# A change to a kernel

A Trainium2 kernel in raw Bass. Each change is traced through the code before it is run; then its result is given, and at the end why.

## The inputs

The reference program's inputs, by name, type and shape:

~~~text
L0_attn_a_inputs_q: float32 [8, 512, 256]
L0_attn_a_Wq: float32 [256, 256]
L0_attn_a_bq: float32 [256]
L0_attn_a_Wk: float32 [256, 256]
L0_attn_a_bk: float32 [256]
L0_attn_a_Wv: float32 [256, 256]
L0_attn_a_bv: float32 [256]
L0_attn_a_Wo: float32 [256, 256]
L0_attn_a_bo: float32 [256]
L0_attn_b_in_proj_w: float32 [1024, 256]
L0_attn_b_conv_w: float32 [512, 512, 4]
L0_attn_b_conv_b: float32 [512]
L0_attn_b_dt_w: float32 [512, 512]
L0_attn_b_dt_b: float32 [512]
L0_attn_b_A_log: float32 [512, 16]
L0_attn_b_D: float32 [512]
L0_attn_b_B_w: float32 [16, 512]
L0_attn_b_C_w: float32 [16, 512]
L0_attn_b_out_w: float32 [256, 512]
L0_ffn_Wr: float32 [256, 8]
L0_ffn_br: float32 [8]
L0_ffn_W1: float32 [8, 256, 512]
L0_ffn_b1: float32 [8, 512]
L0_ffn_W2: float32 [8, 512, 256]
L0_ffn_b2: float32 [8, 256]
~~~

## The kernel

This version passes the check below. Parts that the changes do not touch are left out, as marked.

~~~python
from contextlib import ExitStack
import concourse.bass as bass
from concourse import mybir
P = 128
BATCH, SEQ, D = 8, 512, 256
TOK = BATCH * SEQ
NCH = TOK // P
CPB = SEQ // P
KD = D // P
HEAD = 16
HPT = P // HEAD
E, HID = 8, 512
KH = HID // P
DI, NS, TAPS = 512, 16, 4
KI = DI // P
TILES = NCH + E - 1
# ... lines 17 to 19 left out
PAD = TAPS - 1
HALF = SEQ // 2
TURN_OF = ((0, 0), (0, 1), (1, 1), (1, 0))
PARTS, BOTH_END = 3 * len(TURN_OF), len(TURN_OF) - 1
LN_EPS, NORM_EPS = 1e-5, 1e-6
F32 = mybir.dt.float32
F32R = mybir.dt.float32r
I32 = mybir.dt.int32
U32 = mybir.dt.uint32
ALU = mybir.AluOpType
ACT = mybir.ActivationFunctionType
# ... lines 31 to 66 stand in the diff
DT_FIRST = (2, 3, 4, 5)
TAP_BANK = (7, 1, 0, 1, 0, 1, 0, 1)
AT_BANKS = ((6, 0, 3), (7, 3, 3), (1, 6, 2))
RING, WR = 4, 4
EARLY = 8
FEED_ORDER = (tuple(range(BATCH)), (4, 5, 0, 1, 2, 3, 6, 7))
FEED_PAIR = ([((0, 4), (5, 2), (1, 3))[i % 3] for i in range(BATCH)], [(0, 1)] * BATCH)
FEED_AT = (2, 10, 18, 26, 34, 42, 53)
BACK_AT = (1, 2, 5, 6)
# ... lines 76 to 78 left out
Z_LAST, Y_LAST, OUT_LAST = (7, 4, 7, 4), (5, 0, 1, 7), (2, 3, 6, 4)
def h_buffers():
    free, use = [0.0] * 7, []
    for b in range(BATCH):
        for n in range(NS):
            start = SLOTS * b + KI * n
            i = min(range(7), key=lambda j: (free[j] > start, free[j]))
            free[i] = start + 14.0 if n >= 2 else SLOTS * (b + 1) + (16.0, 18.0)[n]
            use.append(i)
# ... lines 88 to 91 left out
V_TOK, V_PMAX, NV = 0, 1, 2
ROW = D + 2
RUN = NCH + 1
# ... lines 95 to 101 left out
C_LANE = C_TOK + NCH
C_ALL = C_LANE + P
def build(nc, T):
    with ExitStack() as ctx:
        sems = {}
        def S(name):
            if name not in sems:
                sems[name] = ctx.enter_context(nc.semaphore(name))
            return sems[name]
        def sb(name, shape, dt=F32):
            return ctx.enter_context(nc.sbuf_tensor(name, shape, dt))
        x = sb("x", [P, NCH, D])
        vals = sb("vals", [P, NCH, NV])
        scales = sb("scales", [P, NCH, 2])
        mean, rstd, pmax = scales[:, :, 0], scales[:, :, 1], vals[:, :, V_PMAX]
        cst = sb("cst", [P, C_ALL])
        stats = sb("stats", [P, NCH, 6])
        nw = [sb(f"nw{i}", [P, NCH]) for i in range(4)]
# ... lines 120 to 123 left out
        tapw = sb("tapw", [P, TAPS, KD, DI])
        zw = sb("zw", [P, KD, DI])
# ... lines 126 to 139 left out
        arena = sb("arena", [P, AR])
# ... lines 141 to 160 left out
        a_xt = s.take(KD * SEQ).rearrange("p (k t) -> p k t", k=KD)
        a_eq = s.take(KD * SEQ).rearrange("p (k t) -> p k t", k=KD)
        a_rq = s.take(KD * SEQ).rearrange("p (k t) -> p k t", k=KD)
        a_qf = s.take(KD * SEQ).rearrange("p (k t) -> p k t", k=KD)
# ... lines 165 to 170 left out
        a_ot = s.take(KD * SEQ).rearrange("p (k t) -> p k t", k=KD)
# ... lines 172 to 176 left out
        f_xt = [s.take(KD * SEQ).rearrange("p (k t) -> p k t", k=KD) for _ in range(2)]
        router = s.at
        r_lg, r_eq, r_ex, r_oh, r_pm = [s.take(NCH * E) for _ in range(5)]
        r_cum = s.take(E * RUN)
        r_mx, r_se, r_m2, r_pf = [s.take(NCH) for _ in range(4)]
        r_tl, r_te, r_tc = [s.take(E) for _ in range(3)]
        r_cmp2, r_te40, r_hi, r_ge, r_col = s.take(COLS * E), s.take(COLS), s.take(NCH), s.take(NCH * COLS), s.take(COLS)
# ... lines 184 to 194 left out
        assert s.at <= router + 5 * NCH * E, s.at
        s = Space(AR - 2 * KI * DI - KI * D - 3 * HID)
        t_ht = [s.take(HID).rearrange("p (k t) -> p k t", k=KH) for _ in range(2)]
        t_y = [s.take(D) for _ in range(2)]
        s = Space(AR - 2 * KI * DI - KI * D)
        cw = [s.take(KI * DI).rearrange("p (k n) -> p k n", k=KI) for _ in range(2)]
        ipw = s.take(KI * D).rearrange("p (k n) -> p k n", k=KI)
        s = Space(0)
        u_raw = [s.take(KI * SEQ) for _ in range(2)]
        m_u = [u.rearrange("p (k t) -> p k t", k=KI) for u in u_raw]
# ... lines 205 to 210 stand in the diff
        m_h = [s.take(KI * SEQ).rearrange("p (k t) -> p k t", k=KI) for _ in range(5)]
        m_h += [x[:, c:c + 2 * CPB, :].rearrange("p c d -> p (c d)").rearrange("p (k t) -> p k t", k=KI)
                for c in (RING * CPB, (RING + 2) * CPB)]
        def first_h(j):
            return m_h[j].rearrange("p k t -> p (k t)")
        xd_first = first_h(0)[:, 0:2 * KD * HALF].rearrange("p (s k t) -> p s k t", s=2, k=KD)
# ... lines 217 to 227 stand in the diff
        ps = [ctx.enter_context(nc.psum_tensor(f"ps{i}", [P, 512], F32)) for i in range(8)]
        xs = [nc.dram_tensor(f"rows{r}", (TOK + 1, ROW), F32, kind="Internal").ap() for r in range(2)]
        c_rows = [nc.dram_tensor(f"c_rows{i}", (NS, SEQ), F32, kind="Internal").ap() for i in range(2)]
# ... lines 231 to 237 stand in the diff
            return 16 * (LINKS * (i // NS) + (i % NS - 2) // 2 + 1)
        def z_bank(b, o):
            return ps[(Z_LAST if b == BATCH - 1 else Z_BANK)[o]]
        def tiles_done(r, par):
            return r * (TURNS + 1 - par)
        both_bank = ps[DT_FIRST[KI - 1]]
        def dt_bank(n, o):
            return ps[DT_BANK[o] if n else DT_FIRST[o]]
# ... lines 246 to 253 left out
        def _(sp):
# ... lines 255 to 261 left out
            for dst, name in ((zw, "zw"), (dtw, "dtw"), (bcw, "bcw"), (outw, "outw")):
# ... lines 263 to 272 left out
            def store_rows(r, b):
                at = kept(b) if r else b * CPB
                sp.dma_start(xs[r][b * SEQ:(b + 1) * SEQ, 0:D].rearrange("(c p) d -> p c d", p=P),
                             x[:, at:at + CPB, :]).then_inc(S(f"f{r}_rows"), 16)
            def scales_out(r):
                half = RING * SEQ
                sp.wait_ge(S("f_scales"), r + 1)
                for i in range(2):
                    lo = half * (i ^ r)
                    sp.dma_start(xs[r][lo:lo + half, D:ROW].rearrange("(c p) v -> p c v", p=P),
                                 scales[:, i * NCH // 2:(i + 1) * NCH // 2, :]).then_inc(S("scales_out"), 16)
# ... lines 284 to 300 left out
            send_tap(TAPS - 1)
            sp.wait_ge(S("f0_st0"), 16 * (TURNS + 1))
            sp.wait_ge(S("f0_st1"), 16 * TURNS)
            for b in range(BATCH):
                sp.dma_start(x[:, b * CPB:(b + 1) * CPB, :],
                             x_mid[b * SEQ:(b + 1) * SEQ].rearrange("(c p) d -> p c d", p=P))\
                    .then_inc(S(f"ld_mid{min(b, 1)}"), 16)
            def store_c(b):
                sp.wait_ge(S("m_bchi"), b + 1)
                sp.dma_start(c_rows[b % 2], m_bc[NS:2 * NS, :]).then_inc(S("m_cst"), 16)
            store_c(0)
            for b in range(BATCH):
                sp.wait_ge(S("m_cst"), 16 * (b + 1))
                for n in range(NS):
                    i = NS * b + n
                    if i >= RC:
                        sp.wait_ge(S("m_cp"), i - RC + 1)
                    sp.dma_start(m_c[i % RC], c_rows[b % 2][n].partition_broadcast(P)).then_inc(S(f"m_cl{i % RC}"), 16)
                    if n == C_STORE and b < BATCH - 1:
                        store_c(b + 1)
# ... lines 321 to 334 stand in the diff
                    if b == BATCH - 1 and n == NS - 2:
# ... lines 336 to 341 stand in the diff
                            sp.wait_ge(S("m_y0"), KI * (BATCH - 1))
                        sp.dma_start(staged[k], xs[1][k * SEQ:(k + 1) * SEQ, 0:D].rearrange("(c p) d -> p c d", p=P))\
                            .then_inc(S(f"ld_back{k // 2}"), 16)
            sp.wait_ge(S("m_xupd"), 2 * (BATCH - 1) + CPB)
            store_rows(1, BATCH - 1)
            load_ffn(sp, 1)
            scales_out(1)
            send_w1(1)
# ... lines 350 to 352 left out
        def _(g):
# ... lines 354 to 356 left out
            g.tensor_copy(vals[:, :, V_TOK], cst[:, C_TOK:C_TOK + NCH]).then_inc(S("tok"), 1)
            g.wait_ge(S("set"), 2)
            for r in range(2):
                g.dma_start(xs[r][TOK:TOK + 1], zero_row[0:1, :]).then_inc(S("row_zeroed"), 16)
# ... lines 361 to 368 left out
            def gather(r, j):
                g.indirect_dma_start(out=t_x[j % XB], out_offset=None, in_=xs[r],
                                     in_offset=bass.IndirectOffsetOnAxis(ap=idx[:, j:j + 1], axis=0))\
                    .then_inc(S(f"f_x{j % XB}"), 16)
            def send_tiles(r):
# ... lines 374 to 379 left out
                for j in range(TILES):
                    k, par = j // 2, j % 2
                    g.wait_ge(S(f"f{r}_y{par}"), k + 1)
                    g.indirect_dma_start(out=x_mid if r == 0 else T["out"].rearrange("b s d -> (b s) d"),
                                         out_offset=bass.IndirectOffsetOnAxis(ap=idx[:, j:j + 1], axis=0),
                                         in_=t_y[par], in_offset=None, bounds_check=TOK - 1,
                                         oob_is_err=False).then_inc(S(f"f{r}_st{par}"), 16)
                    if j + XB < TILES:
# ... lines 388 to 394 stand in the diff
                g.tensor_tensor(tap_sum[:, j], tapw[:, TAPS - 1 - 2 * j], tapw[:, TAPS - 2 - 2 * j], ALU.add)\
                    .then_inc(S("m_zero"), 1)
            g.wait_ge(S("m_xtc"), KD)
# ... lines 398 to 413 stand in the diff
                g.wait_ge(S("m_scan"), KI * (i + 1))
                g.wait_ge(S(f"m_cl{i % RC}"), 16 * (i // RC + 1))
                g.tensor_tensor(h, h, m_c[i % RC].unsqueeze(1).to_broadcast([P, KI, SEQ]), ALU.mult)\
                    .then_inc(S("m_cp"), 1)
            def add_on(i):
                first = i - i % NS + i % 2
                g.wait_ge(S("m_cp"), i + 1)
                if i - 2 > first:
                    g.wait_ge(S(f"m_chain{i % 2}"), chained(i - 2))
                g.dma_start(m_h[H[first]], m_h[H[i]], accum_op=ALU.add).then_inc(S(f"m_chain{i % 2}"), 16)
            for i in range(BATCH * NS - 1):
                c_product(i)
                if i % NS in NORM_AFTER and i // NS < BATCH - 2:
                    for c in range(CPB):
                        if i % NS == NORM_AFTER[c]:
# ... lines 429 to 431 left out
            for lo, at in ((0, RING * CPB), (RING * CPB, 0)):
                g.tensor_copy(vals[:, lo:lo + RING * CPB, V_TOK], cst[:, C_TOK + at:C_TOK + at + RING * CPB])\
# ... lines 434 to 436 left out
        def _(a):
# ... lines 438 to 447 left out
            def xt_copy(b):
# ... lines 449 to 451 left out
                for k in range(KD):
                    last = a.activation(a_xt[:, k, :], ps[k][:, :], ACT.Copy)
                last.then_inc(S("a_xt"), 1)
            def attention(b, before, more):
# ... lines 456 to 458 left out
                for k in range(KD):
                    a.activation(a_eq[:, k, :], ps[2 + k][:, :], ACT.Exp, bias=bq[:, k:k + 1])
                    last = a.activation(a_rq[:, k, :], ps[2 + k][:, :], ACT.Relu, bias=bq[:, k:k + 1])
# ... lines 462 to 470 left out
            def o_copy(b):
# ... lines 472 to 474 left out
                for k in range(KD):
                    last = a.activation(a_ot[:, k, :], ps[2 + k][:, :], ACT.Copy)
# ... lines 477 to 483 left out
            def x_copy(r, i, k):
# ... lines 485 to 490 left out
                copy = a.activation(x_turned[r][i][:, k, :], ps[FEED_PAIR[r][i][k]][:, :], ACT.Copy)
                if k == KD - 1:
                    copy.then_inc(S("f_xt"), 1)
            def raw_copy(r, i):
                if r and i == 0:
                    a.wait_ge(S("m_cst"), 16 * BATCH)
# ... lines 497 to 499 left out
                a.activation(lg_raw[r][:, at:at + CPB * E], ps[FEED_PAIR[r][i][0]][:, 0:CPB * E], ACT.Copy)\
# ... lines 501 to 513 left out
            def tap_copy(n):
                a.wait_ge(S("tap_mm"), n + 1)
                a.activation(tapw[:, n // KD, n % KD, :], ps[TAP_BANK[n]][:, :], ACT.Copy).then_inc(S("tapw"), 1)
            def feed(r):
                a.wait_ge(S("f_lg"), 2 * r + 1)
                a.activation(r_ex, r_lg, ACT.Exp).then_inc(S("f_ex"), 1)
                if r == 0:
# ... lines 521 to 525 left out
                    a.activation(a_neg[:, :, :], a_neg[:, :, :], ACT.Copy, scale=-0.5).then_inc(S("m_aexp"), 1)
                    a.activation(mvec[:, 1, :], mvec[:, 1, :], ACT.Copy, scale=0.5).then_inc(S("m_aexp"), 1)
                    tap_copy(3)
                def xt(par, n):
                    a.wait_ge(S(f"f{r}_tr{par}"), n + 1)
                    a.wait_ge(S(f"f{r}_ht{par}"), n)
                    a.activation(t_xt[par], ps[par][:, 0:KD * P].rearrange("p (k t) -> p k t", k=KD), ACT.Copy)\
                        .then_inc(S(f"f{r}_xt{par}"), 1)
                def relu(e, par, n):
                    a.wait_ge(S(f"f{r}_ht{par}"), n + 1)
                    a.wait_ge(S(f"f{r}_ymm{par}"), n)
                    for k in range(KH):
                        last = a.activation(t_ht[par][:, k, :], ps[4 + par][:, k * P:(k + 1) * P], ACT.Relu,
                                            bias=b1t[:, row(e), k:k + 1].rearrange("p a b -> p (a b)"))
# ... lines 540 to 545 left out
                xt(0, 0)
                xt(1, 0)
                relu(expert(0), 0, 0)
                def turn(i, more):
                    xt(0, i + 1)
                    relu(expert(2 * i + 1), 1, i)
                    if more:
                        xt(1, i + 1)
                    relu(expert(2 * i + 2), 0, i + 1)
                turn(0, True)
                with a.Fori(1, H - 1) as i:
                    turn(i, True)
                turn(H - 1, False)
            feed(0)
            for n in range(4, KD * TAPS):
                tap_copy(n)
            def m_norm(n, c):
# ... lines 563 to 582 stand in the diff
                    a.wait_ge(S("m_y0"), KI * (n - 2) + o + 1)
                a.activation(m_u[n % 2][:, o, :], ps[CONV_BANK[o]][:, :], ACT.Identity, bias=mvec[:, 0, o:o + 1])\
                    .then_inc(S("m_u"), 1)
            def m_both(o):
                a.wait_ge(S("m_bothmm"), o + 1)
                a.activation(m_u[0][:, o, 1::2], both_bank[:, o % 2 * HALF:(o % 2 + 1) * HALF], ACT.Identity,
                             bias=mvec[:, 0, o:o + 1]).then_inc(S("m_both"), 1)
            def m_bchi(n):
                a.wait_ge(S("m_bcmm"), n + 1)
                if n:
                    a.wait_ge(S("m_cst"), 16 * n)
                a.activation(m_bc[0:2 * NS, :], ps[BC_BANK][0:2 * NS, :], ACT.Copy).then_inc(S("m_bchi"), 1)
            def m_utevac(n, o):
                a.wait_ge(S("m_utr"), KI * n + o + 1)
                a.activation(m_wt[n % 2][:, :, o * P:(o + 1) * P],
                             ps[UT_BANK[o]][:, :].rearrange("p (c d) -> p c d", c=CPB), ACT.Copy)\
                    .then_inc(S("m_utc"), 1)
            def m_thevac(n, o):
                dt = dt_bank(n, o)[:, :]
                a.wait_ge(S("m_dmm"), KI * n + o + 1)
                a.activation(dt, dt, ACT.Tanh, bias=mvec[:, 1, o:o + 1], scale=0.5).then_inc(S("m_th"), 1)
            def m_zevac(b, o):
                a.wait_ge(S("m_zmm"), KI * b + o + 1)
                if b:
                    a.wait_ge(S("m_omm"), 2 * b)
                a.activation(m_sz[:, o, :], z_bank(b, o)[:, :], ACT.Tanh, scale=0.5).then_inc(S("m_zth"), 1)
            def m_skip(b, k):
                if k < 2:
                    a.wait_ge(S("m_sz"), KI * (b + 1))
                if k == 2:
                    a.wait_ge(S("m_xtc"), KD * min(b + 3, BATCH))
# ... lines 614 to 617 left out
                a.activation(ps[Y_BANK[k]][:, :], m_u[b % 2][:, k, :], ACT.Copy, scale=mvec[:, 2, k:k + 1])\
                    .then_inc(S("m_y0"), 1)
            def m_decay(g):
                b, n, k = g // SLOTS, g % SLOTS // KI, g % KI
# ... lines 622 to 627 left out
            def m_input(i, c):
# ... lines 629 to 634 left out
                a.activation(m_dbt[i % 2][:, c, :], m_wt[b % 2][:, c, :], ACT.Copy, bias=1e-6,
                             scale=m_bt[b % 2][:, c, n:n + 1]).then_inc(S("m_dbt"), 1)
            def m_pre(n, q):
                if q in UC_AT:
                    m_uevac(n, UC_AT.index(q))
                if q in UTC_AT:
                    m_utevac(n, UTC_AT.index(q))
                if q == BCC_AT:
                    m_bchi(n)
                if q in TH_AT:
                    m_thevac(n, TH_AT.index(q))
                if n < BATCH - 1 and q in XTC_AT:
                    m_xtcopy(n + 1, XTC_AT.index(q))
            a.wait_ge(S("m_zero"), 2)
            a.wait_ge(S("m_stat0"), 1)
# ... lines 650 to 664 left out
            for c in range(XN):
# ... lines 666 to 669 left out
            for c in range(XN, CPB):
# ... lines 671 to 675 left out
            for b in range(BATCH):
                for q in range(SLOTS):
                    g = SLOTS * b + q
                    if g + AHEAD < SLOTS * BATCH:
                        m_decay(g + AHEAD)
                    if g + KI < SLOTS * BATCH:
                        m_input(g // KI + 1, q % KI)
                    if b and q in SKIP_AT:
                        m_skip(b - 1, SKIP_AT.index(q))
# ... lines 685 to 693 left out
                    zth_at = ZTH_END if b == BATCH - 1 else ZTH_AT
# ... lines 695 to 702 left out
        def _(v):
# ... lines 704 to 712 left out
            def layer_norm_scales(lo=0, hi=NCH, done=0):
                me, m2e, mo, m2o = [stats[:, lo:hi, i] for i in (1, 2, 4, 5)]
                d, q, var, t = [w[:, lo:hi] for w in nw]
# ... lines 716 to 722 left out
                y = rstd[:, lo:hi]
# ... lines 724 to 733 left out
            def ln_apply(out, c):
                return v.tensor_scalar(out, x[:, row(c), :].rearrange("p a d -> p (a d)"), mean[:, row(c)],
                                       rstd[:, row(c)], ALU.subtract, ALU.mult)
# ... lines 737 to 805 left out
            def attention(b, before, more):
# ... lines 807 to 817 left out
                if not before:
                    first_stats(2 * CPB + EARLY, NCH, 2 * CPB)
# ... lines 820 to 839 left out
            def feed(r, updated, n_updated):
# ... lines 841 to 846 left out
                rank = ps[5][:, 0:NCH * E].rearrange(ec, e=E)
# ... lines 848 to 850 left out
                link(v.tensor_tensor(lg, lg_raw[r].rearrange(ce, e=E), rstd.unsqueeze(2).to_broadcast([P, NCH, E]), ALU.mult))
                link(v.tensor_tensor(lg, lg, br[:, :].unsqueeze(1).to_broadcast([P, NCH, E]), ALU.add))
                link(v.tensor_reduce(r_mx, lg, AX.X, ALU.max))
                top = r_mx.unsqueeze(2).to_broadcast([P, NCH, E])
                link(v.tensor_tensor(eq, lg, top, ALU.is_equal))
                v.tensor_tensor(lg, lg, top, ALU.subtract).then_inc(S("f_lg"), 1)
                link(v.tensor_tensor(eq, eq, cst[:, C_DESC:C_DESC + E].unsqueeze(1).to_broadcast([P, NCH, E]), ALU.mult))
                link(v.tensor_reduce(r_m2, eq, AX.X, ALU.max))
                v.tensor_tensor(r_oh.rearrange("p (e c) -> p c e", e=E), eq, r_m2.unsqueeze(2).to_broadcast([P, NCH, E]), ALU.is_equal)\
# ... lines 860 to 875 left out
                link(v.tensor_tensor(pm, rank, cum[:, :, 0:NCH], ALU.add))
# ... lines 877 to 884 left out
                for i in range(NCH // GROUP):
                    cs = slice(GROUP * i, GROUP * (i + 1))
                    if i >= 2:
                        v.wait_ge(S("f_inv"), NCH // GROUP * r + i - 1)
# ... lines 889 to 900 left out
                v.wait_ge(S("f_inv"), NCH // GROUP * (r + 1))
# ... lines 902 to 912 left out
                def bias(k, par):
# ... lines 914 to 929 left out
                for k in range(TURNS):
                    norm(k + 1, 0)
                    bias(k, 0)
# ... lines 933 to 935 left out
                    bias(k, 1)
                    result(k, 1)
                bias(TURNS, 0)
# ... lines 939 to 941 left out
            def shifts(lo, hi):
                v.scalar_tensor_tensor(out=nw[2][:, lo:hi], in0=mean[:, lo:hi], scalar=-1.0, in1=rstd[:, lo:hi],
                                       op0=ALU.mult, op1=ALU.mult).then_inc(S("m_stat0"), 1)
# ... lines 945 to 951 left out
            def m_join(o):
                v.wait_ge(S("m_both"), o + 1)
                v.wait_ge(S("m_umm"), o + 1)
                u = m_u[0][:, o, :].rearrange("p (t s) -> p t s", s=2)
                v.tensor_tensor(u, ps[CONV_BANK[o]][:, :].rearrange("p (s t) -> p t s", s=2),
# ... lines 957 to 960 left out
            def m_btcopy(n):
                v.wait_ge(S("m_btr"), n + 1)
# ... lines 963 to 970 left out
            def m_gate(b, o):
                v.wait_ge(S("m_zth"), KI * b + o + 1)
                v.scalar_tensor_tensor(out=m_sz[:, o, :], in0=m_sz[:, o, :], scalar=1.0,
                                       in1=z_bank(b, o)[:, :], op0=ALU.add, op1=ALU.mult).then_inc(S("m_sz"), 1)
# ... lines 975 to 982 left out
                y = ps[Y_BANK[k]][:, :]
                v.tensor_tensor(y, y, m_h[H[NS * b + 1]][:, k, :], ALU.add).then_inc(S("m_add1"), 1)
            def m_final(b, k):
                v.wait_ge(S("m_add1"), KI * b + k + 1)
                v.wait_ge(S("m_sz"), KI * b + k + 1)
                v.scalar_tensor_tensor(out=m_sz[:, k, :], in0=ps[Y_BANK[k]][:, :], scalar=0.5, in1=m_sz[:, k, :],
                                       op0=ALU.mult, op1=ALU.mult).then_inc(S("m_y"), 1)
            def m_update(b, h, bank):
# ... lines 991 to 998 stand in the diff
                v.wait_ge(S("m_xupd"), 2 * b + c // 2 + 1)
                v.bn_stats(out=stats[:, place(b) + c, :], in_=x[:, kept(b) + c, :]).then_inc(S("m_stat"), 1)
            def m_pre(n, q):
                if q in CLIP_AT:
                    m_clip(n, CLIP_AT.index(q))
                if q == BTC_AT:
                    m_btcopy(n)
                if q in WT_AT:
                    m_weigh(n, WT_AT.index(q))
            def m_scan(g, clip):
                b, n, k = g // SLOTS, g % SLOTS // KI, g % KI
# ... lines 1010 to 1022 left out
            def m_last_product(k):
                v.wait_ge(S("m_scan"), SLOTS * BATCH)
# ... lines 1025 to 1035 left out
            def m_last_add(k):
                v.wait_ge(S("m_y0"), KI * (BATCH - 1) + k + 1)
                v.tensor_tensor(ps[Y_LAST[k]][:, :], ps[Y_LAST[k]][:, :], m_h[H[NS * BATCH - 1]][:, k, :], ALU.add)\
                    .then_inc(S("m_add1"), 1)
            def m_last_final(k):
                v.wait_ge(S("m_add1"), KI * (BATCH - 1) + k + 1)
                v.wait_ge(S("m_sz"), KI * (BATCH - 1) + k + 1)
                v.scalar_tensor_tensor(out=m_sz[:, k, :], in0=ps[Y_LAST[k]][:, :], scalar=0.5, in1=m_sz[:, k, :],
                                       op0=ALU.mult, op1=ALU.mult).then_inc(S("m_y"), 1)
# ... lines 1045 to 1050 stand in the diff
                v.wait_ge(S("m_xupd"), 2 * (BATCH - 1) + c + 1)
                v.bn_stats(out=stats[:, place(BATCH - 1) + c, :], in_=x[:, kept(BATCH - 1) + c, :]).then_inc(S("m_stat"), 1)
            def m_close(b, q):
                for k in range(KI):
                    if q == ADD_AT[0][k]:
                        m_add_even(b, k)
                for k in range(KI):
                    if q == ADD_AT[1][k]:
                        m_add_odd(b, k)
# ... lines 1060 to 1062 left out
            def m_all(clip):
                for b in range(BATCH):
                    for q in range(SLOTS):
                        m_scan(SLOTS * b + q, clip)
# ... lines 1067 to 1070 left out
                        if b and q in UPDATE_AT:
                            m_update(b - 1, UPDATE_AT.index(q), OUT_BANK[UPDATE_AT.index(q)])
                        if b and q in STAT_AT:
                            m_stat(b - 1, STAT_AT.index(q))
                        gate_at = GATE_END if b == BATCH - 1 else GATE_AT
# ... lines 1076 to 1078 left out
            for c in range(CPB, NCH // 2):
                row_stats(c)
            m_join(0)
            for c in range(NCH // 2, NCH - 1):
                row_stats(c)
            link(row_stats(NCH - 1))
            m_join(1)
            layer_norm_scales(CPB, NCH)
            shifts(CPB, NCH)
# ... lines 1088 to 1126 left out
            feed(1, "m_stat", NCH)
        @block.tensor
        def _(t):
            def turned(bank, src, k, n):
                return t.transpose(bank, src[:, k * P:(k + 1) * P], ident)
            def a_turn(b):
# ... lines 1133 to 1135 left out
                for k in range(KD):
                    for c in range(CPB):
                        last = turned(ps[k][:, c * P:(c + 1) * P], a_xn[:, c, :], k, c)
# ... lines 1139 to 1173 left out
            def a_oturn(b, newest_q):
                t.wait_ge(S("a_o"), b + 1)
                t.wait_ge(S("a_eq"), newest_q + 1)
                for k in range(KD):
                    for c in range(CPB):
                        last = turned(ps[2 + k][:, c * P:(c + 1) * P], a_o[:, c, :], k, c)
# ... lines 1180 to 1202 left out
            t.wait_ge(S("set"), 2)
            attention(0, False, True)
            with t.Fori(1, BATCH - 1) as b:
                attention(b, True, True)
            attention(BATCH - 1, True, False)
            def x_turn(r, i):
                b = FEED_ORDER[r][i]
                if r == 0:
                    t.wait_ge(S("a_xadd"), b + 1)
# ... lines 1212 to 1219 stand in the diff
                        t.wait_ge(S("m_wt"), KI * BATCH)
                    elif i < IN_LAST:
                        t.wait_ge(S("f_raw"), BATCH + i)
                    else:
                        t.wait_ge(S("m_scan"), SLOTS * BATCH)
                for c in range(CPB):
# ... lines 1226 to 1232 stand in the diff
                t.wait_ge(S("f_xt"), BATCH * r + i + 1)
                for c in range(CPB):
                    for k in range(KD):
                        last = t.matmul(ps[FEED_PAIR[r][i][0]][:, c * E:(c + 1) * E], x_turned[r][i][:, k, c * P:(c + 1) * P],
                                        wr[:, k, :], start=(k == 0), stop=(k == KD - 1))
                last.then_inc(S("f_lgmm"), 1)
            def tap_part(n, c):
                k, d = n // KD, n % KD
                if c == 0:
# ... lines 1242 to 1244 left out
                    if n >= 2:
                        t.wait_ge(S("tapw"), n - 1)
                mm = t.matmul(ps[TAP_BANK[n]][:, :], ipw[:, c, d * P:(d + 1) * P], cw[k % 2][:, c, :],
                              start=(c == 0), stop=(c == KI - 1))
                if c == KI - 1:
                    mm.then_inc(S("tap_mm"), 1)
# ... lines 1251 to 1276 left out
            def feed(r):
# ... lines 1278 to 1285 left out
                t.matmul(ps[5][:, 0:NCH * E], tri, r_oh, start=True, stop=True).then_inc(S("by_ones"), 1)
# ... lines 1287 to 1290 left out
                for i in range(NCH // GROUP):
                    t.wait_ge(S("f_hot"), NCH // GROUP * r + i + 1)
                    for c in range(GROUP):
                        last = t.matmul(ps[4][:, 0:NV * COLS], r_lo[i % 2][:, c, :],
                                        r_val[i % 2][:, c].rearrange("p v j -> p (v j)"),
                                        start=(i == 0 and c == 0), stop=(i == NCH // GROUP - 1 and c == GROUP - 1))
# ... lines 1297 to 1299 left out
                    elif i < NCH // GROUP - 1:
                        spin(1)
                if r == 0:
                    t.wait_ge(S("tapw"), KD * 2)
                def tr(par, n):
# ... lines 1305 to 1307 left out
                    for k in range(KD):
                        last = turned(ps[par][:, k * P:(k + 1) * P], t_n[par], k, 0)
# ... lines 1310 to 1341 left out
                    odd = expert(2 * i + 1)
                    first(2 * i + 2, 0, i + 1)
                    if i < H - 1:
                        tr(1, i + 1)
                    second(odd, 1, i)
                second(expert(TILES - 1), 0, H)
            feed(0)
            for n in range(4, KD * TAPS):
                tap(n)
# ... lines 1351 to 1356 stand in the diff
                    t.wait_ge(S("m_btc"), n)
# ... lines 1358 to 1364 stand in the diff
                first, last = i % len(TURN_OF) == 0, (i + 1) % len(TURN_OF) == 0
                if o == 0 and i == 0:
                    t.wait_ge(S("m_zero"), 4)
                    t.wait_ge(S("m_xtc"), KD)
                if o == 0 and part and first:
                    t.wait_ge(S("m_xd"), part)
                if o and i == 0:
                    t.wait_ge(S("m_both"), o)
                if o >= 2 and part == 1 and first:
                    t.wait_ge(S("m_utc"), o - 1)
                if part == 0:
                    lo = o % 2 * HALF
                    mm = t.matmul(both_bank[:, lo:lo + HALF], tap_sum[:, j, d, o * P:(o + 1) * P],
                                  m_xt[0][:, d, PAD - 2 * j:PAD - 2 * j + SEQ - 1:2], start=first, stop=last)
                else:
                    lo = (2 - part) * HALF
                    mm = t.matmul(ps[CONV_BANK[o]][:, lo + j:lo + HALF], tapw[:, TAPS - part - 2 * j, d, o * P:(o + 1) * P],
                                  xd_first[:, part - 1, d, 0:HALF - j], start=first, stop=last)
                if i == BOTH_END:
                    mm.then_inc(S("m_bothmm"), 1)
                if i == PARTS - 1:
                    mm.then_inc(S("m_umm"), 1)
            def m_conv(n, o, i):
                if o == 0 and i == 0:
                    t.wait_ge(S("m_xtc"), KD * n + 1)
                if o == 0 and i == TAPS:
                    t.wait_ge(S("m_xtc"), KD * n + 2)
                if o == 1 and i == 0 and n >= 2:
                    t.wait_ge(S("m_wt"), KI * n)
# ... lines 1394 to 1400 stand in the diff
            def m_uturn(n, o):
                t.wait_ge(S("m_u"), KI * n + o + 1)
                for c in range(CPB):
                    last = t.transpose(ps[UT_BANK[o]][:, c * P:(c + 1) * P], m_u[n % 2][:, o, c * P:(c + 1) * P], ident)
                last.then_inc(S("m_utr"), 1)
            def m_bcmm(n, k):
                if k == 0:
                    t.wait_ge(S("m_xtc"), KD * (n + 1))
# ... lines 1409 to 1411 left out
                mm = t.matmul(ps[BC_BANK][0:2 * NS, :], bcw[:, k, :], m_u[n % 2][:, k, :], start=(k == 0), stop=(k == KI - 1))
                if k == KI - 1:
                    mm.then_inc(S("m_bcmm"), 1)
            def m_dtmm(n, o, k):
# ... lines 1416 to 1424 left out
                mm = t.matmul(dt_bank(n, o)[:, :], dtw[:, k, o * P:(o + 1) * P], m_u[n % 2][:, k, :],
                              start=(k == 0), stop=(k == KI - 1))
                if k == KI - 1:
                    mm.then_inc(S("m_dmm"), 1)
            def m_bturn(n):
                t.wait_ge(S("m_bchi"), n + 1)
                for c in range(CPB):
                    last = t.transpose(ps[BT_BANK][:, c * P:c * P + 2 * NS], m_bc[0:2 * NS, c * P:(c + 1) * P],
                                       ident[0:2 * NS, 0:2 * NS])
                last.then_inc(S("m_btr"), 1)
# ... lines 1435 to 1439 left out
            def m_zmm(b, o, k):
                if b == BATCH - 1 and k == 0:
                    t.wait_ge(S("m_sz"), KI * b + max(o - 1, 0))
                    t.wait_ge(S("m_xupd"), 2 * b - 1)
                if b < BATCH - 1 and k == 0:
                    if o < 2 and b:
                        t.wait_ge(S("m_xupd"), 2 * (b - 1) + o + 1)
                    if o < 2 and not b:
# ... lines 1448 to 1454 stand in the diff
            def m_out(b, h, i):
                if i == 0:
                    t.wait_ge(S("m_y"), KI * (b + 1))
                    t.wait_ge(S("m_sz"), KI * (b + 1))
                c, k = 2 * h + i // KI, i % KI
                mm = t.matmul(ps[OUT_BANK[h]][:, (c % 2) * D:(c % 2) * D + D], m_sz[:, k, c * P:(c + 1) * P],
                              outw[:, k, :], start=(k == 0), stop=(k == KI - 1))
                if i == 2 * KI - 1:
                    mm.then_inc(S("m_omm"), 1)
            def m_spread(g):
                b, n, k = g // SLOTS, g % SLOTS // KI, g % KI
                if k == 0:
                    t.wait_ge(S("m_dbt"), g + CPB - CPB // 2)
                if g == 0:
                    t.wait_ge(S("m_dbt0"), CPB // 2)
                if g >= 3:
                    t.wait_ge(S("m_scan"), g - 2)
                for c in range(CPB):
                    last = turned(ps[SCAN_BANK[g % 3]][:, c * P:(c + 1) * P], m_dbt[g // KI % 2][:, c, :], k, c)
                last.then_inc(S("m_tr"), 1)
# ... lines 1475 to 1481 stand in the diff
                for k in range(KI):
                    if q == BC_AT[k]:
                        m_bcmm(n, k)
                for o in range(KI):
                    for k in range(KI):
                        if q == DT_AT[o][k]:
                            m_dtmm(n, o, k)
                    if q == DTT_AT[o]:
                        m_dturn(n, o)
                if q == BT_AT:
                    m_bturn(n)
                for c in range(CPB):
                    if n < BATCH - 1 and q == XT_AT[c]:
                        m_turn(n + 1, c)
            def m_late(b, q):
                for h in range(2):
                    for i in range(2 * KI):
                        if b and q == OUT_AT[h][i]:
                            m_out(b - 1, h, i)
                for o in range(KI):
                    for k in range(KD):
                        if q == (Z_END if b == BATCH - 1 else Z_AT)[o][k]:
                            m_zmm(b, o, k)
            def y_sum(buffer, k, start, stop):
                mm = t.matmul(ps[Y_LAST[k]][:, :], ident, m_h[buffer][:, k, :], start=start, stop=stop)
                if stop:
                    mm.then_inc(S("m_ysum"), 1)
            def m_spin(b, q):
                t.wait_ge(S("m_wt"), KI * (b + 2))
                for _ in range(SPIN_AT.count(q)):
# ... lines 1512 to 1555 left out
            for c in range(XN):
                m_turn(1, c)
            m_dturn(0, 3)
            for c in range(XN, CPB):
                m_turn(1, c)
            for b in range(BATCH):
                for q in range(SLOTS):
                    g = SLOTS * b + q
                    m_spread(g)
# ... lines 1565 to 1570 stand in the diff
                    for i in range(IN_LAST):
                        if q == FEED_AT[i]:
                            x_turn(1, i)
                        if q == FEED_AT[i] + 4:
                            logits(1, i)
                    m_sum(q)
            t.wait_ge(S("m_chain1"), chained(end - 5))
            for k in range(KI):
# ... lines 1579 to 1583 left out
            for k in range(KI):
                t.wait_ge(S("m_y"), KI * (BATCH - 1) + k + 1)
                for c in range(CPB):
                    mm = t.matmul(ps[OUT_LAST[c]][:, 0:D], m_sz[:, k, c * P:(c + 1) * P], outw[:, k, :],
                                  start=(k == 0), stop=(k == KI - 1))
                    if k == KI - 1:
                        mm.then_inc(S("m_omm"), 1)
# ... lines 1591 to 1593 left out
def kernel(**inputs):
# ... lines 1595 to 1612 left out
    cst[:, C_TOK:C_TOK + NCH] = np.arange(NCH) * P + i[:, None] - TOK
    B = "L0_attn_b_"
    arrays = {
# ... lines 1616 to 1625 left out
        "zw": a(B + "in_proj_w")[DI:2 * DI].T,
# ... lines 1627 to 1639 left out
    T["out"] = nc.dram_tensor("out_x", (BATCH, SEQ, D), mb.dt.float32, kind="ExternalOutput").ap()
# ... lines 1641 to 1643 left out
~~~

## The check

Each version is built for the chip and then run in the instruction-level simulator with its race detector on. The run must end, and the outputs must be finite and agree with the reference within bounds. A version can fail by a data race, a semaphore race, a deadlock, NaN or inf, wrong values, a read of memory that it has not written, or a refusal by the build. The simulator fills memory that was never written with NaN and refuses most reads of bytes that still belong to an earlier tile. The race detector takes semaphore waits and drains, with what follows from them, as order. Queue order serves between TensorE's matmuls and transposes, except in the row-tile case below; on another engine it does not order a compute instruction's write after an earlier compute instruction's read, whatever the distance. It also counts as data races, when nothing orders them, two engines on one PSUM bank and 32-partition quadrant, reads included; two matmuls from different row tiles of one tiling mode into one bank and quadrant; and two Pool instructions in which different Q7 cores both read or both write the same 16 partitions, the cores being counted from each operand's start partition. A wait on an engine's compute instruction covers its earlier compute instructions. Most reads of SBUF or PSUM bytes last written under another tensor's name are refused, padding included.

## Change 1, to the kernel above

~~~diff
--- before.py
+++ after.py
@@ -31,36 +31,37 @@
 AX = mybir.AxisListType
 ds = bass.DynSlice
 RC, RA, AHEAD = 2, 5, 3
-XN = 2
+XN, XTS = 2, 3
 SLOTS = NS * KI
 LINKS = NS // 2 - 1
-CONV_AT = ((0, 1, 2, 2, 3, 4, 5, 6), (7, 8, 8, 10, 11, 12, 13, 14), (14, 15, 16, 17, 18, 20, 21, 21), (22, 23, 24, 26, 28, 29, 30, 30))
-UT_AT = (12, 19, 25, 34)
-OUT_AT = ((23, 25, 25, 26, 28, 29, 32, 33), (38, 39, 41, 43, 43, 47, 49, 49))
-BC_AT = (19, 23, 27, 34)
-DT_AT = ((33, 34, 36, 36), (37, 38, 39, 40), (43, 44, 45, 47), (48, 49, 50, 51))
-DTT_AT = (40, 44, 50, 55)
-BT_AT = 41
-SPIN_AT = (59, 61, 62)
+CONV_AT = ((-6, -5, -4, -3, -3, -2, -1, 0), (1, 2, 3, 3, 4, 5, 6, 7), (8, 9, 10, 10, 11, 12, 13, 14), (15, 16, 17, 18, 19, 20, 21, 22))
+UT_AT = (6, 12, 18, 26)
+OUT_AT = ((23, 24, 25, 26, 27, 29, 30, 32), (34, 36, 37, 39, 41, 42, 44, 46))
+BC_AT = (23, 25, 27, 28)
+DT_AT = ((28, 29, 30, 31), (32, 33, 34, 35), (38, 39, 40, 41), (44, 45, 46, 47))
+DTT_AT = (36, 40, 46, 52)
+BT_AT = 33
+SPIN_AT = ()
 C_STORE = 10
-Z_AT = ((52, 53), (54, 55), (56, 57), (58, 59))
-XT_AT = (52, 53, 55, 57)
-UC_AT = (10, 18, 25, 32)
-UTC_AT = (12, 21, 31, 36)
-BCC_AT = 35
-TH_AT = (37, 41, 47, 52)
-ZTH_AT = (54, 56, 58, 60)
-NORM_AFTER = (9, 10, 11, 12)
-XTC_AT = (61, 63)
+N_LOAD = 5
+Z_AT = ((48, 49), (50, 51), (55, 57), (59, 61))
+XT_AT = (50, 51, 53, 54)
+UC_AT = (4, 10, 16, 24)
+UTC_AT = (9, 14, 21, 29)
+BCC_AT = 30
+TH_AT = (33, 37, 43, 49)
+ZTH_AT = (51, 53, 59, 62)
+NORM_AFTER = (8, 9, 10, 10)
+XTC_AT = (55, 57)
 ADD_AT = ((7, 8, 10, 15), (12, 14, 14, 17))
 FINAL_AT = (13, 15, 17, 21)
-UPDATE_AT = (34, 50)
-STAT_AT = (36, 38, 58, 63)
-SKIP_AT = (3, 5, 8, 16)
-CLIP_AT = (38, 42, 48, 52)
-WT_AT = (40, 45, 51, 56)
-BTC_AT = 44
-GATE_AT = (55, 57, 59, 61)
+UPDATE_AT = (34, 48)
+STAT_AT = (36, 38, 56, 61)
+SKIP_AT = (3, 5, 8, 17)
+CLIP_AT = (34, 38, 44, 50)
+WT_AT = (37, 42, 48, 53)
+BTC_AT = 35
+GATE_AT = (52, 54, 60, 63)
 XT_BANK, CONV_BANK, UT_BANK, OUT_BANK = (0, 7), (0, 1, 0, 1), (0, 1, 0, 1), (4, 5)
 BC_BANK, BT_BANK, DT_BANK, DTT_BANK, Z_BANK, Y_BANK = 7, 7, (0, 1, 0, 1), (0, 1, 0, 1), (4, 5, 4, 5), (4, 5, 7, 4)
 SCAN_BANK = (2, 3, 6)
@@ -205,6 +206,9 @@
         m_dt = [s.take(KI * SEQ).rearrange("p (k t) -> p k t", k=KI) for _ in range(2)]
         m_sz = s.take(KI * SEQ).rearrange("p (k t) -> p k t", k=KI)
         m_xt = [s.take(KD * (SEQ + PAD)).rearrange("p (k t) -> p k t", k=KD) for _ in range(2)]
+        freed = x[:, 2 * CPB:4 * CPB, :].rearrange("p c d -> p (c d)")
+        m_xt.append(freed[:, 0:KD * (SEQ + PAD)].rearrange("p (k t) -> p k t", k=KD))
+        m_xn = freed[:, 3 * SEQ:3 * SEQ + XN * D].rearrange("p (c d) -> p c d", c=XN)
         m_wt = [s.take(CPB * DI).rearrange("p (c d) -> p c d", c=CPB) for _ in range(2)]
         m_dbt = [s.take(CPB * DI).rearrange("p (c d) -> p c d", c=CPB) for _ in range(2)]
         m_a = [s.take(SEQ) for _ in range(RA)]
@@ -217,11 +221,12 @@
         tap_sum = first_h(1).rearrange("p (j k n) -> p j k n", j=2, k=KD)
         m_c = [s.take(SEQ) for _ in range(RC)]
         m_bc = s.take(SEQ)
-        m_xn = m_bc.rearrange("p (c d) -> p c d", c=XN)
+        xn_first = m_bc.rearrange("p (c d) -> p c d", c=XN)
         halves = [[w.rearrange("p c d -> p (c d)")[:, i * KD * SEQ:(i + 1) * KD * SEQ].rearrange("p (k t) -> p k t", k=KD)
                    for i in range(2)] for w in (m_wt[0], m_dbt[0])]
         staged = [w[:, i * CPB * D:(i + 1) * CPB * D].rearrange("p (c d) -> p c d", c=CPB)
                   for w in (m_dt[0].rearrange("p k t -> p (k t)"), u_raw[0]) for i in range(2)]
+        staged += [tapw[:, k].rearrange("p d n -> p (d n)").rearrange("p (c d) -> p c d", c=CPB) for k in range(2)]
         x_turned = ([f_xt[i % 2] for i in range(BATCH)], [halves[i // IN_LAST][i % 2] for i in range(BATCH)])
         lg_raw = (r_pm, m_bc[:, 0:NCH * E])
         c_end = u_raw[0][:, 0:SEQ]
@@ -231,7 +236,9 @@
         x_mid = nc.dram_tensor("residual", (TOK, D), F32, kind="Internal").ap()
         block = ctx.enter_context(nc.Block())
         def kept(b):
-            return CPB * (b % RING)
+            return CPB if b == BATCH - 1 else 0
+        def rows_in(n):
+            return CPB if n else 0
         def place(b):
             return CPB * ((b + RING) % BATCH)
         def chained(i):
@@ -321,14 +328,29 @@
                     if n == NS - 3 and b:
                         sp.wait_ge(S("m_xupd"), 2 * b)
                         store_rows(1, b - 1)
-                    if n == 2 and 2 <= b < BATCH - 2:
-                        new = b + RING - 2
+                    if n == 2 and b >= 2:
                         sp.wait_ge(S("f1_rows"), 16 * (b - 1))
                         if b > 2:
-                            sp.wait_ge(S("ld_again"), 16 * (b - 2))
-                        sp.dma_start(x[:, kept(new):kept(new) + CPB, :],
-                                     x_mid[new * SEQ:(new + 1) * SEQ].rearrange("(c p) d -> p c d", p=P))\
-                            .then_inc(S("ld_again"), 16)
+                            sp.wait_ge(S("ld_late"), 16 * (b - 2))
+                        sp.dma_start(x[:, 0:CPB, :], x_mid[(b - 1) * SEQ:b * SEQ].rearrange("(c p) d -> p c d", p=P))\
+                            .then_inc(S("ld_late"), 16)
+                    if n == N_LOAD and b < BATCH - 2:
+                        sp.wait_ge(S("m_xn"), CPB * (b + 2))
+                        if b:
+                            sp.wait_ge(S("ld_rows"), 16 * b)
+                        sp.dma_start(x[:, CPB:2 * CPB, :],
+                                     x_mid[(b + 2) * SEQ:(b + 3) * SEQ].rearrange("(c p) d -> p c d", p=P))\
+                            .then_inc(S("ld_rows"), 16)
+                    if n == NS - 2 and b == BATCH - 2:
+                        sp.wait_ge(S("m_umm"), KI * BATCH)
+                        sp.wait_ge(S("f1_rows"), 16 * (BATCH - 2))
+                        for k in range(RING, BATCH - 2):
+                            sp.dma_start(staged[k], xs[1][k * SEQ:(k + 1) * SEQ, 0:D].rearrange("(c p) d -> p c d", p=P))\
+                                .then_inc(S("ld_back0"), 16)
+                        sp.wait_ge(S("m_xn"), NCH)
+                        sp.wait_ge(S("ld_rows"), 16 * (BATCH - 2))
+                        sp.dma_start(x[:, CPB:2 * CPB, :], x_mid[(BATCH - 1) * SEQ:BATCH * SEQ].rearrange("(c p) d -> p c d", p=P))\
+                            .then_inc(S("ld_rows"), 16)
                     if b == BATCH - 1 and n == NS - 4:
                         sp.wait_ge(S("f_tr"), BATCH + FEED_ORDER[1].index(2) + 1)
                         sp.dma_start(c_end, c_rows[b % 2][NS - 1].partition_broadcast(P)).then_inc(S("m_c_end"), 16)
@@ -336,6 +358,8 @@
                         break
                     if b == BATCH - 1 and n in BACK_AT:
                         k = BACK_AT.index(n)
+                        if k == 0:
+                            sp.wait_ge(S("ld_back0"), 32)
                         sp.wait_ge(S("f1_rows"), 16 * RING)
                         sp.wait_ge(S("m_exp"), SLOTS * (BATCH - 1))
                         if k >= 2:
@@ -388,7 +412,7 @@
                         gather(r, j + XB)
             send_tiles(0)
             g.wait_ge(S("m_stat0"), 1)
-            for xt in m_xt:
+            for xt in m_xt[0:2]:
                 g.memset(xt[:, :, 0:PAD], 0.0).then_inc(S("m_zero"), 1)
             for j in (1, 0):
                 g.wait_ge(S("tapw"), KD * (TAPS - 2 * j))
@@ -398,16 +422,16 @@
             for s in range(2):
                 g.tensor_tensor(xd_first[:, s], m_xt[0][:, :, PAD + 1 - 2 * s:PAD + SEQ - 2 * s:2],
                                 m_xt[0][:, :, PAD:PAD + SEQ - 1:2], ALU.subtract).then_inc(S("m_xd"), 1)
+            g.wait_ge(S("m_stat0"), 2)
+            g.memset(m_xt[2][:, :, 0:PAD], 0.0).then_inc(S("m_zero"), 1)
             def m_norm(n, c):
                 if c == 0:
-                    g.wait_ge(S("m_cst"), 16 * n)
-                    g.wait_ge(S("m_btr"), n)
-                    if n >= RING:
-                        g.wait_ge(S("ld_again"), 16 * (n - RING + 1))
+                    g.wait_ge(S("m_xct"), CPB * n)
+                    g.wait_ge(S("ld_rows"), 16 * (n - 1))
                 if c >= XN:
                     g.wait_ge(S("m_xct"), CPB * n + c - XN + 1)
                 i = CPB * n + c
-                g.tensor_scalar(m_xn[:, c % XN, :], x[:, kept(n) + c, :], rstd[:, i:i + 1], nw[2][:, i:i + 1],
+                g.tensor_scalar(m_xn[:, c % XN, :], x[:, rows_in(n) + c, :], rstd[:, i:i + 1], nw[2][:, i:i + 1],
                                 ALU.mult, ALU.add).then_inc(S("m_xn"), 1)
             def c_product(i):
                 h = m_h[H[i]]
@@ -563,20 +587,19 @@
                 if c == 0:
                     a.wait_ge(S("m_stat0"), min(n, 1) + 1)
                     if n:
-                        a.wait_ge(S("m_cst"), 16 * n)
-                        a.wait_ge(S("m_btr"), n)
-                    if n >= RING:
-                        a.wait_ge(S("ld_again"), 16 * (n - RING + 1))
+                        a.wait_ge(S("m_xct"), CPB * n)
                 if c >= XN:
                     a.wait_ge(S("m_xct"), CPB * n + c - XN + 1)
                 i = CPB * n + c
-                a.activation(m_xn[:, c % XN, :], x[:, kept(n) + c, :], ACT.Identity, bias=nw[2][:, i:i + 1],
+                a.activation((m_xn if n else xn_first)[:, c % XN, :], x[:, rows_in(n) + c, :], ACT.Identity, bias=nw[2][:, i:i + 1],
                              scale=rstd[:, i:i + 1]).then_inc(S("m_xn"), 1)
             def m_xtcopy(n, k):
                 a.wait_ge(S("m_xct"), CPB * (n + 1))
-                if n >= 2 and k == 0:
-                    a.wait_ge(S("m_zmm"), KI * (n - 1))
-                a.activation(m_xt[n % 2][:, k, PAD:], ps[XT_BANK[k]][:, :], ACT.Copy).then_inc(S("m_xtc"), 1)
+                if n == 2 and k == 0:
+                    a.wait_ge(S("m_zero"), 5)
+                if n >= XTS and k == 0:
+                    a.wait_ge(S("m_zmm"), KI * (n - XTS + 1))
+                a.activation(m_xt[n % XTS][:, k, PAD:], ps[XT_BANK[k]][:, :], ACT.Copy).then_inc(S("m_xtc"), 1)
             def m_uevac(n, o):
                 a.wait_ge(S("m_umm"), KI * n + o + 1)
                 if n >= 2:
@@ -991,8 +1014,8 @@
                 v.wait_ge(S("m_omm"), 2 * b + h + 1)
                 c = kept(b) + 2 * h
                 xv = x[:, c:c + 2, :]
-                if b >= RING:
-                    v.wait_ge(S("ld_again"), 16 * (b - RING + 1))
+                if b:
+                    v.wait_ge(S("ld_late"), 16 * b)
                 v.tensor_tensor(xv, ps[bank][:, :].rearrange("p (c d) -> p c d", c=2), xv, ALU.add)\
                     .then_inc(S("m_xupd"), 1)
             def m_stat(b, c):
@@ -1045,6 +1068,7 @@
             def m_last_update(c):
                 done = 2 * (BATCH - 1) + c + 1
                 v.wait_ge(S("m_omm"), done)
+                v.wait_ge(S("ld_rows"), 16 * (BATCH - 1))
                 xv = x[:, kept(BATCH - 1) + c, :]
                 v.tensor_tensor(xv, ps[OUT_LAST[c]][:, 0:D], xv, ALU.add).then_inc(S("m_xupd"), 1)
             def m_last_stat(c):
@@ -1212,8 +1236,8 @@
                     if i >= 3:
                         t.wait_ge(S("f_raw"), i - 2)
                 else:
-                    if b < RING:
-                        t.wait_ge(S(f"ld_back{b // 2}"), 32)
+                    if b < BATCH - 2:
+                        t.wait_ge(S(f"ld_back{b // 2 % 2}"), 64 if b < 2 else 32)
                     else:
                         t.wait_ge(S("m_xupd"), 2 * b + 1 if b == BATCH - 1 else 2 * (b + 1))
                     if i == 0:
@@ -1226,7 +1250,7 @@
                     if r and b == BATCH - 1 and c:
                         t.wait_ge(S("m_xupd"), 2 * b + c + 1)
                     for k in range(KD):
-                        rows = staged[b][:, c, :] if r and b < RING else x[:, (kept(b) if r else CPB * b) + c, :]
+                        rows = staged[b][:, c, :] if r and b < BATCH - 2 else x[:, (kept(b) if r else CPB * b) + c, :]
                         last = turned(ps[FEED_PAIR[r][i][k]][:, c * P:(c + 1) * P], rows, k, c)
                 last.then_inc(S("f_tr"), 1)
             def logits(r, i):
@@ -1351,6 +1375,7 @@
             t.wait_ge(S("tapw"), TAPS * KD)
             def m_turn(n, c):
                 t.wait_ge(S("m_xn"), CPB * n + c + 1)
+                xn = m_xn if n else xn_first
                 if n == 1 and c == 0:
                     t.wait_ge(S("m_utc"), KI)
                 if n and c == 0:
@@ -1358,7 +1383,7 @@
                 if n >= 2 and c == 0:
                     t.wait_ge(S("m_wt"), KI * (n - 1) + 3)
                 for k in range(KD):
-                    last = turned(ps[XT_BANK[k]][:, c * P:(c + 1) * P], m_xn[:, c % XN, :], k, c)
+                    last = turned(ps[XT_BANK[k]][:, c * P:(c + 1) * P], xn[:, c % XN, :], k, c)
                 last.then_inc(S("m_xct"), 1)
             def m_conv_first(o, i):
                 part, (d, j) = i // len(TURN_OF), TURN_OF[i % len(TURN_OF)]
@@ -1394,7 +1419,7 @@
                 if o >= 2 and i == 0:
                     t.wait_ge(S("m_utc"), KI * n + o - 1)
                 d, k = i // TAPS, i % TAPS
-                mm = t.matmul(ps[CONV_BANK[o]][:, :], tapw[:, k, d, o * P:(o + 1) * P], m_xt[n % 2][:, d, k:k + SEQ],
+                mm = t.matmul(ps[CONV_BANK[o]][:, :], tapw[:, k, d, o * P:(o + 1) * P], m_xt[n % XTS][:, d, k:k + SEQ],
                               start=(i == 0), stop=(i == TAPS * KD - 1))
                 if i == TAPS * KD - 1:
                     mm.then_inc(S("m_umm"), 1)
@@ -1448,7 +1473,7 @@
                         t.wait_ge(S("m_wt"), KI)
                     if o >= 2:
                         t.wait_ge(S("m_sz"), KI * b + o - 1)
-                mm = t.matmul(z_bank(b, o)[:, :], zw[:, k, o * P:(o + 1) * P], m_xt[b % 2][:, k, PAD:],
+                mm = t.matmul(z_bank(b, o)[:, :], zw[:, k, o * P:(o + 1) * P], m_xt[b % XTS][:, k, PAD:],
                               start=(k == 0), stop=(k == KD - 1))
                 if k == KD - 1:
                     mm.then_inc(S("m_zmm"), 1)
@@ -1475,7 +1500,7 @@
             def m_prep(n, q):
                 for o in range(KI):
                     for i in range(TAPS * KD):
-                        if q == CONV_AT[o][i]:
+                        if q == CONV_AT[o][i] or n == 1 and q == 0 and CONV_AT[o][i] < 0:
                             m_conv(n, o, i)
                     if q == UT_AT[o]:
                         m_uturn(n, o)
@@ -1565,6 +1590,10 @@
                     m_late(b, q)
                     if b < BATCH - 1:
                         m_prep(b + 1, q)
+                        for o in range(KI):
+                            for i in range(TAPS * KD):
+                                if b < BATCH - 2 and q - SLOTS == CONV_AT[o][i]:
+                                    m_conv(b + 2, o, i)
                         if q in SPIN_AT:
                             m_spin(b, q)
                         continue
~~~

### Trace

1. Hunks in order.
 - Constants: new slot tables, `XTS` = 3, `N_LOAD` = 5, `SPIN_AT` empty, negative `CONV_AT`.
 - `m_xt[2]` and `m_xn` become views of `x` chunks 8..15; `xn_first` stays on `m_bc`; `staged` gains two views of `tapw`.
 - `kept` becomes 0, or 4 for batch 7; `rows_in` is new.
 - SP: `ld_late` loads x[0:4], `ld_rows` loads x[4:8], and two early loads fill `staged[4]` and `staged[5]` on `ld_back0`, with a wait of 32 before k = 0.
 - GpSimd: memset of the third pad, new `m_norm` waits.
 - ACT: `m_norm`, `m_xtcopy`.
 - VectorE: waits on `ld_late` and `ld_rows`.
 - TensorE: `x_turn`, `m_turn`, conv and z on `% XTS`, conv o=0 moved one batch earlier.

2. Sizes. `freed` has 8*256 = 2048 columns. `m_xt[2]` takes 2*515 = 1030, and `m_xn` takes 1536..2047, so they are disjoint. Chunks 8..15 miss `m_h[5]` and `m_h[6]`, which start at chunk 16. `tapw[:, k]` holds 2*512 = 1024 = CPB*D columns. Nothing new is allocated.

3. Are chunks 8..15 still needed when first overwritten? The VectorE row statistics precede `shifts(CPB, NCH)`, the second `m_stat0` increment. GpSimd's memset follows `g.wait_ge(S("m_stat0"), 2)`, and ACT's `m_norm(1, 0)` waits `min(n, 1) + 1` = 2. A wait covers VectorE's earlier reads. GpSimd issues `m_xd` before that wait, and `m_join` needs only it, so no cycle forms.

4. `m_zero`: two memsets, two tap sums, then the third memset give 5. `m_xtcopy(2, 0)` waits 5. The TensorE wait of 4 is still met by the first four.

5. `m_xt` reuse: copy n=3 writes `m_xt[0]` after `KI * (n - XTS + 1)` = 4, all z of batch 0. n=7 waits 20, z of batch 4, whose slot is 1 as well. Earlier conv reads on TensorE are covered by that wait. Pads are never rewritten.

6. `m_xn` reuse: batch 1 by ACT waits `m_xct` 4; batch 2 by GpSimd waits 8. Chunks c >= 2 wait for transpose c-2. For n=2, c=2 needs 9 and c=3 needs 10. The handover from ACT to GpSimd is ordered through TensorE's `m_xn` wait.

7. `ld_rows`: b=0..5 issue six loads, b=6 the seventh. GpSimd `m_norm(2)` waits 16 and `m_norm(7)` waits 96. Load b=0 waits `m_xn` 8 (batch 1 read); b=5 waits 28 (batch 6 read); the last waits 32. `m_last_update` waits 112 = 7*16. Each load first waits for its predecessors, so no count is filled by a later transfer.

8. `ld_late`: b=2 loads batch 1 after `f1_rows` 16 (batch 0 stored); b=7 loads batch 6 after 96. `m_update(1)` waits 16, `m_update(6)` 96. Could the load overtake `m_stat(b-1, 3)` at slot 61, which reads the same rows? At b'=b+1, n=2, SP has waited `m_cp` >= NS*b'+1. That product waited `m_scan` KI*(NS*b'+1), and VectorE issues that scan after slot 61. Ordered.

9. `staged[4]` and `[5]`: at b=6, n=14, `m_umm` 32 means every conv is done with `tapw`; the last conv sits at slot 22. `f1_rows` 96 covers the stores of batches 0..5; the sixth was issued at n=13. `ld_back0` reaches 32, SP waits 32, then k=0,1 bring 64. `x_turn` for b=4,5 waits 32, for b=0,1 64, and for b=2,3 `ld_back1` 32. As the Trainium skill's DMA page warns, only a full count proves landing; each wait here is a full count, with the second pair issued after the first.

10. Conv order: m_prep(1, 0) emits i=0..7 at once, six negative slots holding i=0..6 and slot 0 holding i=7. For later batches, b=0..5 emit conv(b+2, 0, 0..6) at slots 58..63 and m_prep emits i=7 at slot 0. No matmul is duplicated or missing. (Slots -6..-1 hold seven entries, since -3 occurs twice.)

11. Bank 0 near the end of a batch: third weigh at 48, XT transposes 50..54 after `m_wt` KI*(n-1)+3, copy at 55, conv at 58 waiting `m_xtc` KD*n+1 and +2. Nothing else enters bank 0 until `m_uevac` at 4. Bank 1: conv o=1 waits `m_wt` KI*n for n >= 2. For n=1 it has no such wait and now stands at slot 1. Does another engine still read bank 1 for batch 0? `m_spread(0)` waits `m_dbt` and `m_dbt0`; each `m_input` reads all 512 columns of a chunk of `m_wt`, so it must follow all four weighs. ACT's own wait is in left-out lines, but its read needs it in the passing version too.

12. Bank 0 again: conv o=2 at slot 8 waits `m_utc` KI*n+1, which ACT gives at slot 9. TensorE has already issued spread(8) and uturn 0 (slot 6). ACT at 9 prepares decay 12 and the next input, which need scans and spreads of at most 8. No cycle.

13. `m_u`: `m_uevac` at 4, 10, 16, 24 follows `m_skip` at 3, 5, 8, 17, with the `m_y0` wait kept. Bank 7: BC matmul 23..28, copy 30, BT 33, copy 35, XT 50 after `m_btc`. The y sum there ends with final k=2 at 17; the lines guarding BC's entry are left out.

14. Deadlock through GpSimd: c=3 now follows product 10 and waits for transpose 1 at slot 51. Spread 51 needs 49 scans, so h of state 12 must have a buffer. Tracing `h_buffers`, state 12 reuses state 7's buffer. State 7's add must be issued before iteration 10's norm; the call to `add_on` is left out, but the buffer model frees after 14 slots, or 3.5 states, so a lag of at most two is indicated. That suffices.

15. The removed spin's wait on `m_wt` KI*(b+2): its dependants on banks 0 and 1 have their own waits (step 11). The removed `m_cst` and `m_btr` waits in `m_norm` guarded `m_bc`, which only batch 0 now uses for norms; `m_bchi` still waits `m_cst` 16*n.

16. Z: o=1 at slot 50 waits the update at 48; o=2 at 55 waits gate 0 at 52; o=3 at 59 waits gate 1 at 54. Gate 3 at 63 follows tanh 62 and matmul 61. The chains run forward.

17. No fault emerges. The riskiest new access is the `ld_late` overwrite of x[0:4] behind slow statistics, closed by the `m_cp` wait; the remaining doubt is the left-out `add_on` lag in step 14 and the bank guards. The forecast is a pass.

Verdict before the run: it passes the check (chance of passing: 80 in 100).

### Result

The version passed the check.

## Why change 1 passed

A near version failed with a data race:

~~~text
RaceCondition: Single-core race (core 0)
READ(arena) without proper synchronization with prior op WRITE(arena) which is Activation instruction #343, but this READ is only synchronized with Activation instructions through #341.
Prior Instruction I-3511 : ACT Activation wait:S[m_xct]>=8 out=[dt.float32@arena_set+11788:[[34850, 128], [1, 512]]] in=[dt.float32@ps7_set:[[512, 128], [1, 512]], 0, 1, 0] func=ActivationFunctionType.Copy  update:S[m_xtc]++1
[cut]
~~~

From that version to this one:

~~~diff
--- before.py
+++ after.py
@@ -1501,5 +1501,5 @@
                 for o in range(KI):
                     for i in range(TAPS * KD):
-                        if q == CONV_AT[o][i] or n == 1 and q == 1 and CONV_AT[o][i] < 0:
+                        if q == CONV_AT[o][i] or n == 1 and q == 0 and CONV_AT[o][i] < 0:
                             m_conv(n, o, i)
                     if q == UT_AT[o]:
~~~

The tightest place is batch 1's first convolution. `m_conv(1, 0, i)` has only two waits that guard its input: at `i == 0`, `m_xtc` >= `KD * n + 1` = 3, and at `i == TAPS` (4), `m_xtc` >= 4. Every later matmul relies on coming after them on TensorE.

`CONV_AT[0]` has seven negative entries for i = 0..6 and 0 for i = 7. `q == CONV_AT[o][i] or n == 1 and q == 0 and CONV_AT[o][i] < 0` emits all eight at slot 0 for batch 1, and the inner loop runs i upward, so both waits precede i = 7. For n >= 2 the negative slots fall in the batch before, again in order.

The near version tests `q == 1`. Then i = 7 is emitted alone at slot 0, before i = 0..6, with no wait of its own. It reads `m_xt[1][:, 1, 3:515]`. The prior write in the message waits `S[m_xct]>=8`, reads ps7 and increments `m_xtc`: `m_xtcopy(1, 1)`, as `XT_BANK[1]` is 7. The reader is not named; likely it is this matmul. The kernel before the change had nonnegative, nondecreasing entries, so i = 0 and 4 always came first.

The deciding rule comes from the code (waits tied to i) and the message. That `start` and `stop` would also be out of order was not run to a value.

On a chip. No chip run of this version is shown, and a pass in the simulator leaves that open.

The trace in hindsight. The forecast was right. Step 10 decided it: the matmuls i = 0..7 come at once at slot 0, none missing. It did not say that the waits at i = 0 and i = 4 must precede i = 7, which is what the near version breaks.

Step 3 is false in "`m_join` needs only it": it waits `m_both` and `m_umm`, and that chain also needs `m_zero` 4 from GpSimd, though those increments too precede the new wait, so no cycle follows.

Steps 11, 13 and 14 leaned on left-out lines: the weigh order behind `m_input`, the entry guard of bank 7, and the `add_on` lag. The pass settles these doubts for the simulator.

To carry over. When a slot table is moved so that some matmuls of one accumulation are emitted by a special case, check that the emitted order still puts the index carrying each wait before every index that relies on it.
